# A change to a kernel

A Trainium2 kernel in raw Bass. Each change is traced through the code before it is run; then its result is given, and at the end why.

## The inputs

The reference program's inputs, by name, type and shape:

~~~text
L0_attn_x: float32 [1, 1024, 256]
L0_attn_w_qkv: float32 [256, 768]
L0_attn_w_out: float32 [256, 256]
L0_attn_decay_param: float32 [16]
L0_ffn_router_w: float32 [8, 256]
L0_ffn_w_gate_up: float32 [8, 256, 1024]
L0_ffn_w_down: float32 [8, 512, 256]
L0_ffn_shared_gate_up: float32 [256, 1024]
L0_ffn_shared_down: float32 [512, 256]
~~~

## The kernel

This version passes the check below. Parts that the changes do not touch are left out, as marked.

~~~python
from contextlib import ExitStack
import concourse.bass as bass
from concourse import mybir
ALU = mybir.AluOpType
ACT = mybir.ActivationFunctionType
AX = mybir.AxisListType
F32 = mybir.dt.float32
F32R = mybir.dt.float32r
BF16 = mybir.dt.bfloat16
I32 = mybir.dt.int32
P = 128
HEADS = 16
EPS_LN = 1e-5
EPS_DEN = 1e-6
SLOTS = 144
HS = SLOTS // 2
WARM = 14
def build(nc, x, w_qkv, w_out, decay_param, router_w, w_gate_up, w_down, shared_gate_up, shared_down, out):
    _, T, D = x.shape
    E, _, F2 = w_gate_up.shape
    F = F2 // 2
    NT = T // P
    KC = D // P
    FC = F // P
    NH = T // 512
    TH = NT // NH
    HC = HEADS // KC
    HD = D // HEADS
    TILES = (T + E * (SLOTS - 1)) // SLOTS
    STEPS = (T - 1) // SLOTS
    ROWS = (TILES + 2) * SLOTS
    x_rows = x.rearrange("a (i p) d -> p (a i) d", p=P)
    out_rows = out.rearrange("a (i p) d -> p (a i) d", p=P)
    sorted_rows = nc.dram_tensor("sorted_rows", (ROWS, D), F32, kind="Internal").ap()
    rden_rows = nc.dram_tensor("rden_rows", (NT * D, P), F32, kind="Internal").ap()
    with ExitStack() as ctx:
        def sb(name, shape, dt):
            return ctx.enter_context(nc.sbuf_tensor(name, shape, dt))
        def sem(name):
            return ctx.enter_context(nc.semaphore(name))
        ident = sb("ident", [P, P], F32)
        before = sb("before", [P, P], BF16)
        ones = sb("ones", [P, P], BF16)
        eps = sb("eps", [P, 1], F32)
        root_eps = sb("root_eps", [P, 1], F32)
        head_of = sb("head_of", [P, HC], F32)
        spread = sb("spread", [HEADS, KC, P], F32)
        em = sb("em", [P, E], F32)
        em_int = sb("em_int", [P, E], I32)
        steps_int = sb("steps_int", [P, E, STEPS], I32)
        steps = sb("steps", [P, E, STEPS], F32)
        restart = sb("restart", [P, E, NT], F32)
        ones8 = sb("ones8", [P, E], F32)
        ZK = 16
        ZW = ROWS * D // P // ZK
        zeros = sb("zeros", [P, ZW], F32)
        x_sb = sb("x_sb", [P, NT, D], F32)
        xn = sb("xn", [P, NT, D], F32)
        bn = sb("bn", [P, NT, 6], F32)
        mv = sb("mv", [P, NT, 2], F32)
        ve = sb("ve", [P, NT], F32)
        sd = sb("sd", [P, NT], F32)
        rs = sb("rs", [P, NT], F32)
        rt = sb("rt", [P, NT], F32)
        rstd = sb("rstd", [P, NT], F32)
        shift = sb("shift", [P, NT], F32)
        xT_hi = sb("xT_hi", [P, KC, T], F32R)
        xT_lo = sb("xT_lo", [P, KC, T], F32R)
        router = sb("router", [E, D], F32)
        rT = sb("rT", [P, KC, 2, E], F32R)
        low_logits = sb("low_logits", [P, E, NT], F32)
        logits = sb("logits", [P, E, NT], F32)
        top = sb("top", [P, NT], F32)
        is_top = sb("is_top", [P, E, NT], F32)
        cand = sb("cand", [P, E, NT], F32)
        first = sb("first", [P, NT], F32)
        chosen = sb("chosen", [P, E, NT], BF16)
        upto = sb("upto", [P, E, NT], F32)
        pos = sb("pos", [P, E, NT], F32)
        over = sb("over", [P, E, STEPS], F32)
        tiles_of = sb("tiles_of", [P, E], F32)
        tiles_one = sb("tiles_one", [P, E], F32)
        tiles_upto = sb("tiles_upto", [P, E], F32)
        base = sb("base", [P, E], F32)
        slot = sb("slot", [P, NT], F32)
        slot_row = sb("slot_row", [P, NT], I32)
        plan = sb("plan", [1, E], I32)
        gexp = sb("gexp", [P, NT], F32)
        gone = sb("gone", [P, NT], F32)
        gate = sb("gate", [P, NT], F32)
        wqkv = sb("wqkv", [P, KC, 3 * D], F32)
        wqkv_hi = sb("wqkv_hi", [P, KC, 3 * D], F32R)
# ... lines 93 to 102 left out
        kv_sb = sb("kv_sb", [P, 512], F32)
        q_sb = sb("q_sb", [P, KC, T], F32)
        ksum = sb("ksum", [P, KC, T], F32)
        kvsum = sb("kvsum", [P, KC, T], F32)
        den = sb("den", [P, NT * HEADS], F32)
        rden = sb("rden", [P, NT * HEADS], F32)
# ... lines 109 to 114 left out
        sdn = sb("sdn", [P, FC, D], F32)
        hT_hi = [sb(f"hT_hi{n}", [P, FC, 512], F32R) for n in range(NH)]
        hT_lo = [sb(f"hT_lo{n}", [P, FC, 512], F32R) for n in range(NH)]
        gu = [sb(f"gu{p}", [P, KC, F2], F32) for p in range(2)]
        dn = [sb(f"dn{p}", [P, FC, D], F32) for p in range(2)]
        yT = sb("yT", [P, KC, SLOTS], F32)
        yrow = sb("yrow", [HS, 2, D], F32)
        early = wqkv[:, :, :].rearrange("p c n -> p (c n)")
        xg = early[0:HS, 0:2 * D].rearrange("p (j d) -> p j d", j=2)
        xgT = k_sb[:, 0:KC * SLOTS].rearrange("p (c s) -> p c s", c=KC)
        hr = early[:, 2 * D:2 * D + FC * SLOTS].rearrange("p (f s) -> p f s", f=FC)
        lrow = early[0:2 * E, 0:T].rearrange("p (n t) -> p n t", n=NH)
        second_hi = wqkv_hi[:, :, :].rearrange("p c n -> p (c n)")
        second_lo = wqkv_lo[:, :, :].rearrange("p c n -> p (c n)")
        sdn_hi = second_hi[:, 0:FC * D].rearrange("p (f d) -> p f d", f=FC)
        sdn_lo = second_lo[:, 0:FC * D].rearrange("p (f d) -> p f d", f=FC)
        wout_hi = second_hi[:, FC * D:(FC + KC) * D].rearrange("p (c d) -> p c d", c=KC)
        wout_lo = second_lo[:, FC * D:(FC + KC) * D].rearrange("p (c d) -> p c d", c=KC)
        h_sb = sgu[:, 0, :].rearrange("p (b t) -> p b t", b=2)
        act_sb = rz
        silu_sb = [early[:, 2 * D:].rearrange("p (b t) -> p b t", b=2), rz]
        rspread = ksum
        y_tok = q_sb[:, :, :].rearrange("p c (j d) -> p (c j) d", d=D)
        ps = ctx.enter_context(nc.psum_tensor("ps", [P, 8, 512], F32))
        ROUTE = 6
        logit_ps = ps[:, 7, 0:NT * 2 * E].rearrange("p (i h e) -> p h e i", h=2, e=E)
        rank_ps = ps[:, ROUTE, 128:128 + NT * E]
        count_ps = ps[:, ROUTE, 192:192 + NT * E]
        s_x = [sem(f"s_x{n}") for n in range(2 * NH)]
        s_router = sem("s_router")
        s_dec = sem("s_dec")
        s_wqkv = sem("s_wqkv")
        s_wout = sem("s_wout")
        s_sgu = sem("s_sgu")
        s_sdn = sem("s_sdn")
        s_gu = [sem(f"s_gu{p}") for p in range(2)]
        s_dn = [sem(f"s_dn{p}") for p in range(2)]
        s_zero = sem("s_zero")
        s_const = sem("s_const")
        s_var = sem("s_var")
        s_sd = sem("s_sd")
# ... lines 156 to 167 left out
        s_top = sem("s_top")
        s_gexp = sem("s_gexp")
        s_chosen = sem("s_chosen")
        s_rank = sem("s_rank")
# ... lines 172 to 177 left out
        s_wlo = sem("s_wlo")
        s_dece = sem("s_dece")
        s_dech = sem("s_dech")
        s_decp = sem("s_decp")
        s_qkv = sem("s_qkv")
        s_er = sem("s_er")
        s_kv = sem("s_kv")
        s_q = sem("s_q")
        s_qmin = sem("s_qmin")
        s_qk = sem("s_qk")
        s_den = sem("s_den")
        s_rden = sem("s_rden")
        s_rdT = sem("s_rdT")
        s_rdTc = sem("s_rdTc")
        s_rdram = sem("s_rdram")
        s_spread = sem("s_spread")
        s_att = sem("s_att")
        s_atth = sem("s_atth")
        s_attl = sem("s_attl")
# ... lines 197 to 218 left out
        s_gather = sem("s_gather")
# ... lines 220 to 222 left out
        s_out = sem("s_out")
        s_dve = sem("s_dve")
        block = ctx.enter_context(nc.Block())
        gu_dram = w_gate_up.rearrange("e (c p) n -> e p c n", p=P)
        dn_dram = w_down.rearrange("e (c p) n -> e p c n", p=P)
        gate_bank = [4, 0, 2, 4] + [2, 0, 4, 2]
        def three(o, w_hi, w_lo, m_hi, m_lo, start, stop):
            nc.tensor.matmul(o, w_hi, m_hi, start=start, stop=False)
            nc.tensor.matmul(o, w_hi, m_lo, start=False, stop=False)
            return nc.tensor.matmul(o, w_lo, m_hi, start=False, stop=stop)
        @block.sync
        def _(sp):
            for n in range(2 * NH):
                two = slice(2 * n, 2 * n + 2)
                sp.dma_start(x_sb[:, two, :], x_rows[:, two, :]).then_inc(s_x[n], 16)
            sp.dma_start(router[:, :], router_w).then_inc(s_router, 16)
            sp.dma_start(dec_in[:, :], decay_param.rearrange("(h o) -> h o", o=1)).then_inc(s_dec, 16)
            sp.dma_start(wqkv[:, :, :], w_qkv.rearrange("(c p) n -> p c n", p=P)).then_inc(s_wqkv, 16)
            sp.wait_ge(s_wqkv, 16)
            sp.dma_start(sgu[:, :, :], shared_gate_up.rearrange("(c p) n -> p c n", p=P)).then_inc(s_sgu, 16)
            sp.wait_ge(s_const, 1)
            sp.dma_start(sorted_rows.rearrange("r d -> (r d)").rearrange("(p k w) -> p k w", p=P, k=ZK),
                         zeros[:, :].unsqueeze(1).broadcast_to([P, ZK, ZW])).then_inc(s_zero, 16)
            sp.dma_start(sdn[:, :, :], shared_down.rearrange("(c p) n -> p c n", p=P)).then_inc(s_sdn, 16)
            sp.dma_start(wout[:, :, :], w_out.rearrange("(c p) n -> p c n", p=P)).then_inc(s_wout, 16)
            for e in range(2):
                sp.dma_start(gu[e][:, :, :], gu_dram[e]).then_inc(s_gu[e], 16)
                sp.dma_start(dn[e][:, :, :], dn_dram[e]).then_inc(s_dn[e], 16)
            def refill(i, p):
                done = sp.value_load(plan[0:1, bass.ds(2 * i + p, 1)], min_val=1, max_val=TILES)
                sp.wait_ge(s_gup, 2 * done)
                sp.dma_start(gu[p][:, :, :], gu_dram[bass.ds(2 * i + (p + 2), 1)].rearrange("e p c n -> p (e c) n")).then_inc(s_gu[p], 16)
                sp.wait_ge(s_down, done)
                sp.dma_start(dn[p][:, :, :], dn_dram[bass.ds(2 * i + (p + 2), 1)].rearrange("e p c n -> p (e c) n")).then_inc(s_dn[p], 16)
            sp.wait_ge(s_scatter, 16 * NT)
            sp.wait_ge(s_wlo, 3)
            sp.dma_start(xg, sorted_rows[SLOTS:2 * SLOTS, :].rearrange("(j p) d -> p j d", p=HS)).then_inc(s_xg0, 16)
            sp.wait_ge(s_rdTc, 1)
            sp.dma_start(rden_rows.rearrange("(q d) t -> q d t", d=HD), rdT[:, :].unsqueeze(1).broadcast_to([NT * HEADS, HD, P])).then_inc(s_rdram, 16)
            sp.wait_ge(s_plan, 1)
            with sp.Fori(0, E // 2 - 1) as i:
                for p in range(2):
                    refill(i, p)
            sp.wait_ge(s_rdram, 16)
            for c in range(KC):
                sp.dma_start(rspread[:, c, :].rearrange("p (i t) -> p i t", i=NT),
                             rden_rows.rearrange("(i c p) t -> c p i t", c=KC, p=P)[c]).then_inc(s_spread, 16)
            for i in range(NT):
                sp.wait_ge(s_fin, i + 1)
                sp.dma_start(out_rows[:, i, :], x_sb[:, i, :]).then_inc(s_out, 16)
            sp.wait_ge(s_out, 16 * NT)
        @block.gpsimd
        def _(pool):
            pool.memset(eps[:, :], EPS_LN)
            pool.memset(zeros[:, :], 0.0).then_inc(s_const, 1)
            pool.memset(ident[:, :], 0.0).then_inc(s_const, 1)
            pool.memset(ones[:, :], 1.0).then_inc(s_const, 1)
            pool.memset(head_of[:, :], 1.0).then_inc(s_const, 1)
            pool.memset(spread[:, :, :], 1.0).then_inc(s_const, 1)
            pool.wait_ge(s_const, 5)
            pool.affine_select(out=ident[:, :], in_=ident[:, :], compare_op=ALU.not_equal, fill=1.0,
                               base=0, pattern=[[-1, P]], channel_multiplier=1).then_inc(s_const, 1)
            pool.affine_select(out=before[:, :], in_=ones[:, :], compare_op=ALU.is_gt, fill=0.0,
                               base=0, pattern=[[1, P]], channel_multiplier=-1).then_inc(s_const, 1)
            pool.affine_select(out=head_of[:, :], in_=head_of[:, :], compare_op=ALU.is_ge, fill=0.0,
                               base=0, pattern=[[-HD, HC]], channel_multiplier=1).then_inc(s_const, 1)
            pool.affine_select(out=spread[:, :, :], in_=spread[:, :, :], compare_op=ALU.is_ge, fill=0.0,
                               base=0, pattern=[[P, KC], [1, P]], channel_multiplier=-HD).then_inc(s_const, 1)
            pool.wait_ge(s_const, 9)
            pool.affine_select(out=head_of[:, :], in_=head_of[:, :], compare_op=ALU.is_ge, fill=0.0,
                               base=HD - 1, pattern=[[HD, HC]], channel_multiplier=-1).then_inc(s_const, 1)
            pool.affine_select(out=spread[:, :, :], in_=spread[:, :, :], compare_op=ALU.is_ge, fill=0.0,
                               base=HD - 1, pattern=[[-P, KC], [-1, P]], channel_multiplier=HD).then_inc(s_const, 1)
            pool.iota(em_int[:, :], pattern=[[1, E]], base=-E, channel_multiplier=0).then_inc(s_const, 1)
            pool.iota(steps_int[:, :, :], pattern=[[0, E], [SLOTS, STEPS]], base=SLOTS,
                      channel_multiplier=0).then_inc(s_const, 1)
            pool.memset(restart[:, :, :], 1.0).then_inc(s_const, 1)
            pool.memset(ones8[:, :], 1.0).then_inc(s_const, 1)
            pool.memset(yT[:, :, :], 0.0).then_inc(s_yT, 1)
            pool.memset(yrow[:, :, :], 0.0).then_inc(s_yrow, 1)
            pool.wait_ge(s_const, 15)
            pool.memset(restart[:, :, 0:1], 0.0).then_inc(s_const, 1)
            pool.tensor_copy(em[:, :], em_int[:, :]).then_inc(s_const, 1)
            pool.tensor_copy(steps[:, :, :], steps_int[:, :, :]).then_inc(s_const, 1)
            for k, j in enumerate((1, 2, 0)):
                if k == 0:
                    pool.wait_ge(s_whk, 1)
                else:
                    pool.wait_ge(s_whi, k)
                cols = slice(j * D, (j + 1) * D)
                pool.tensor_tensor(wqkv_lo[:, :, cols], wqkv[:, :, cols], wqkv_hi[:, :, cols].bitcast(F32), ALU.subtract).then_inc(s_wlo, 1)
            for k in range(4):
                pool.wait_ge(s_shi, k + 1)
                c, cols = k // 2, slice((k % 2) * F, (k % 2 + 1) * F)
                pool.tensor_tensor(sgu_lo[:, c, cols], sgu[:, c, cols], sgu_hi[:, c, cols].bitcast(F32), ALU.subtract).then_inc(s_slo, 1)
            pool.wait_ge(s_zero, 16)
            pool.wait_ge(s_yrow, 1)
            pool.dma_start(sorted_rows[0:SLOTS, :].rearrange("(j p) d -> p j d", p=HS), yrow[:, :, :]).then_inc(s_ystore, 16)
            n, c = 0, 1
            pool.wait_ge(s_er, 4)
            pool.tensor_scalar(ez[:, 1, :], ez[:, 1, :], 1.0, None, ALU.min).then_inc(s_qmin, 1)
            pool.wait_ge(s_qmin, 1)
            pool.tensor_tensor(q_sb[:, c, n * 512:(n + 1) * 512], ez[:, 1, :], rz[:, 1, :], ALU.add).then_inc(s_q, 1)
            pool.wait_ge(s_slot, 1)
            for i in range(NT):
                pool.wait_ge(s_xs, i + 1)
                pool.indirect_dma_start(sorted_rows, bass.IndirectOffsetOnAxis(ap=slot_row[:, i:i + 1], axis=0),
                                        xn[:, i, :], None).then_inc(s_scatter, 16)
            pool.wait_ge(s_phi, 2)
            pool.tensor_tensor(wout_lo, wout[:, :, :], wout_hi.bitcast(F32), ALU.subtract).then_inc(s_plo, 1)
            pool.wait_ge(s_plan, 1)
            total = pool.value_load(plan[0:1, E - 1:E], min_val=E, max_val=TILES)
            with pool.Fori(0, total) as t:
                pool.wait_ge(s_xgT, t + 1)
                pool.dma_start(xg, sorted_rows[bass.ds(t * SLOTS + 2 * SLOTS, SLOTS), :].rearrange("(j p) d -> p j d", p=HS)).then_inc(s_xg, 16)
                pool.wait_ge(s_yrow, t + 2)
                pool.dma_start(sorted_rows[bass.ds(t * SLOTS, SLOTS), :].rearrange("(j p) d -> p j d", p=HS), yrow[:, :, :]).then_inc(s_ystore, 16)
            pool.wait_ge(s_yrow, total + 2)
            pool.dma_start(sorted_rows[bass.ds(total * SLOTS, SLOTS), :].rearrange("(j p) d -> p j d", p=HS), yrow[:, :, :]).then_inc(s_ystore, 16)
            pool.wait_ge(s_ystore, 16 * total + 32)
            pool.sem_inc(s_stored, 1)
            pool.wait_ge(s_stored, 1)
            for i in range(NT):
                pool.indirect_dma_start(y_tok[:, i, :], None, sorted_rows,
                                        bass.IndirectOffsetOnAxis(ap=slot_row[:, i:i + 1], axis=0)).then_inc(s_gather, 16)
            pool.wait_ge(s_gather, 16 * NT)
            pool.wait_ge(s_xg, 16 * total)
        @block.scalar
        def _(act):
            A = nc.scalar.activation
            def norm(n):
                act.wait_ge(s_rstd, n + 1)
                for i in (n * TH + 2, n * TH + 3):
                    A(xn[:, i, :], x_sb[:, i, :], ACT.Identity, scale=rstd[:, i:i + 1], bias=shift[:, i:i + 1]).then_inc(s_xna, 1)
            def x_hi(n):
                act.wait_ge(s_xT, TH * (n + 1))
                for c in range(KC):
                    A(xT_hi[:, c, n * 512:(n + 1) * 512], ps[:, 4 + c, :], ACT.Copy).then_inc(s_xhi, 1)
            act.wait_ge(s_const, 1)
            A(root_eps[:, :], eps[:, :], ACT.Sqrt)
            act.wait_ge(s_var, 1)
# ... lines 364 to 376 left out
            def scale_tokens(tiles):
                act.wait_ge(s_xT, NT)
                act.wait_ge(s_slot, 1)
                for i in tiles:
                    A(xn[:, i, :], xn[:, i, :], ACT.Identity, scale=gate[:, i:i + 1]).then_inc(s_xs, 1)
            for a in range(2 * NH):
                if a == 2:
                    act.wait_ge(s_top, 1)
                    A(gexp[:, :], top[:, :], ACT.Exp, scale=-1.0).then_inc(s_gexp, 1)
                for j, t in ((0, 3 * a), (1, 3 * a + 2)):
                    act.wait_ge(s_qkv, t + 1)
                    if a >= 1:
                        act.wait_ge((s_kv, s_q)[j], a)
                    A(ez[:, j, :], ps[:, t % 4, :], ACT.Exp)
                    A(rz[:, j, :], ps[:, t % 4, :], ACT.Relu).then_inc(s_er, 1)
                    if t == 0:
                        x_hi(1)
                    if t == 3:
                        act.wait_ge(s_wlo, 3)
                        act.wait_ge(s_lrow, NH)
                        A(lrow[:, 1, :], ps[0:2 * E, ROUTE, :], ACT.Copy).then_inc(s_lcopy, 1)
                    if t in (8, 9,):
# ... lines 399 to 404 left out
            def sorted_copy(done, bank):
                act.wait_ge(s_xgT, done)
                A(xgT, ps[:, bank, 0:KC * SLOTS].rearrange("p (c s) -> p c s", c=KC), ACT.Copy).then_inc(s_xgc, 1)
            def shared_silu(n):
                for f in range(FC + 1):
# ... lines 410 to 420 left out
                    if n == 1 and f < KC:
                        act.wait_ge(s_att, f + 1)
                        A(att_hi[:, f, :], kvsum[:, f, :], ACT.Copy).then_inc(s_atth, 1)
                    if n == 0 and f == FC:
                        sorted_copy(1, 7)
# ... lines 426 to 431 left out
            shared_silu(0)
            act.wait_ge(s_q, 2 * NH)
            act.wait_ge(s_plan, 1)
            total = act.value_load(plan[0:1, E - 1:E], min_val=E, max_val=TILES)
            with act.Fori(0, total) as t:
                for h in range(2):
                    act.wait_ge(s_gup, 2 * t + (h + 1))
                    A(act_sb[:, h, 0:2 * SLOTS], ps[:, 2 * h, 0:2 * SLOTS], ACT.Silu).then_inc(s_silu, 1)
                sorted_copy(t + 2, 4)
                act.wait_ge(s_down, t + 1)
                A(yT[:, :, :], ps[:, 5:7, 0:SLOTS], ACT.Copy).then_inc(s_yT, 1)
            shared_silu(1)
        @block.vector
        def _(dve):
            steps_done = [0]
            def link(ins):
                steps_done[0] += 1
                ins.then_inc(s_dve, 1)
                dve.wait_ge(s_dve, steps_done[0])
            V = nc.vector
            def statistics(i):
                if i % 2 == 0:
                    dve.wait_ge(s_x[i // 2], 16)
                return V.bn_stats(bn[:, i, :], x_sb[:, i, :])
            def variances(n):
                for i in range(n * TH, (n + 1) * TH):
                    ins = V.bn_aggr(mv[:, i, :], bn[:, i, :])
                ins.then_inc(s_var, 1)
                dve.wait_ge(s_var, n + 1)
                h = slice(n * TH, (n + 1) * TH)
                V.tensor_scalar(ve[:, h], mv[:, h, 1], EPS_LN, None, ALU.add)
            def normalise(n):
                h = slice(n * TH, (n + 1) * TH)
                dve.wait_ge(s_sd, n + 1)
                link(V.reciprocal(rs[:, h], sd[:, h]))
                link(V.scalar_tensor_tensor(rt[:, h], rs[:, h], -0.5, rs[:, h], ALU.mult, ALU.mult))
                link(V.tensor_tensor(rt[:, h], rt[:, h], ve[:, h], ALU.mult))
                link(V.scalar_tensor_tensor(rstd[:, h], rt[:, h], 1.5, rs[:, h], ALU.add, ALU.mult))
                V.scalar_tensor_tensor(shift[:, h], mv[:, h, 0], -1.0, rstd[:, h], ALU.mult, ALU.mult).then_inc(s_rstd, 1)
                for i in (n * TH, n * TH + 1):
                    V.tensor_scalar(xn[:, i, :], x_sb[:, i, :], mv[:, i, 0:1], rstd[:, i:i + 1], ALU.subtract, ALU.mult).then_inc(s_xn, 1)
            def x_lo(n):
                cols = slice(n * 512, (n + 1) * 512)
                for c in range(KC):
                    dve.wait_ge(s_xhi, 2 * n + c + 1)
                    V.tensor_tensor(xT_lo[:, c, cols], ps[:, 4 + c, :], xT_hi[:, c, cols].bitcast(F32), ALU.subtract).then_inc(s_xlo, 1)
            em_b = em[:, :].unsqueeze(2).broadcast_to([P, E, NT])
            flat = "p e i -> p (e i)"
            def choose():
                dve.wait_ge(s_logit, 1)
                link(V.tensor_copy(low_logits[:, :, :], logit_ps[:, 1, :, :]))
                link(V.tensor_tensor(logits[:, :, :], low_logits[:, :, :], logit_ps[:, 0, :, :], ALU.add))
                V.tensor_reduce(top[:, :], logits[:, :, :].rearrange("p e i -> p i e"), AX.X, ALU.max).then_inc(s_top, 1)
                dve.wait_ge(s_top, 1)
                link(V.tensor_tensor(is_top[:, :, :], logits[:, :, :], top[:, :].unsqueeze(1).broadcast_to([P, E, NT]), ALU.is_equal))
                dve.wait_ge(s_const, 18)
                link(V.tensor_tensor(cand[:, :, :], is_top[:, :, :], em_b, ALU.mult))
                link(V.tensor_reduce(first[:, :], cand[:, :, :].rearrange("p e i -> p i e"), AX.X, ALU.min))
                V.tensor_tensor(chosen[:, :, :], em_b, first[:, :].unsqueeze(1).broadcast_to([P, E, NT]), ALU.is_equal).then_inc(s_chosen, 1)
            def place():
                dve.wait_ge(s_rank, 1)
                link(V.tensor_tensor_scan(upto[:, :, :].rearrange(flat), restart[:, :, :].rearrange(flat), count_ps, 0.0, ALU.mult, ALU.add))
                link(V.tensor_tensor(pos[:, :, :].rearrange(flat), upto[:, :, :].rearrange(flat), count_ps, ALU.subtract))
                link(V.tensor_tensor(pos[:, :, :].rearrange(flat), pos[:, :, :].rearrange(flat), rank_ps, ALU.add))
                link(V.tensor_tensor(over[:, :, :], upto[:, :, NT - 1:NT].broadcast_to([P, E, STEPS]), steps[:, :, :], ALU.is_gt))
                link(V.tensor_reduce(tiles_of[:, :], over[:, :, :], AX.X, ALU.add))
                link(V.tensor_scalar(tiles_one[:, :], tiles_of[:, :], 1.0, None, ALU.add))
                link(V.tensor_tensor_scan(tiles_upto[:, :], ones8[:, :], tiles_one[:, :], 0.0, ALU.mult, ALU.add))
                link(V.tensor_tensor(base[:, :], tiles_upto[:, :], tiles_one[:, :], ALU.subtract))
                link(V.scalar_tensor_tensor(pos[:, :, :], base[:, :].unsqueeze(2).broadcast_to([P, E, NT]), float(SLOTS), pos[:, :, :], ALU.mult, ALU.add))
                link(V.tensor_tensor(pos[:, :, :], pos[:, :, :], chosen[:, :, :], ALU.mult))
                link(V.tensor_reduce(slot[:, :], pos[:, :, :].rearrange("p e i -> p i e"), AX.X, ALU.add))
                dve.wait_ge(s_gexp, 1)
                link(V.tensor_scalar(gone[:, :], gexp[:, :], 1.0, None, ALU.add))
                V.reciprocal(gate[:, :], gone[:, :])
                V.tensor_scalar(slot_row[:, :], slot[:, :], float(SLOTS), None, ALU.add).then_inc(s_slot, 1)
                V.tensor_copy(plan[:, :], tiles_upto[0:1, :]).then_inc(s_plan, 1)
            for i in range(TH):
                ins = statistics(i)
            link(ins)
            variances(0)
            normalise(0)
            dve.wait_ge(s_wqkv, 16)
            V.tensor_copy(wqkv_hi[:, :, D:2 * D], wqkv[:, :, D:2 * D]).then_inc(s_whk, 1)
            dve.wait_ge(s_rhi, 1)
            V.tensor_tensor(rT[:, :, 1, :], ps[:, 7, 0:KC * E].rearrange("p (c e) -> p c e", e=E),
                            rT[:, :, 0, :].bitcast(F32), ALU.subtract).then_inc(s_rlo, 1)
            statistics(TH)
            statistics(TH + 1)
            x_lo(0)
            statistics(TH + 2)
            link(statistics(TH + 3))
            variances(1)
            normalise(1)
# ... lines 526 to 528 left out
            dve.wait_ge(s_dece, 1)
            link(V.tensor_scalar(dec_1[:, :], dec_e[:, :], 1.0, None, ALU.add))
            V.reciprocal(dec_h[:, :], dec_1[:, :]).then_inc(s_dech, 1)
            for a in range(2 * NH):
                n, c = a // 2, a % 2
                cols = slice(n * 512, (n + 1) * 512)
                rate = decay[:, c:c + 1].broadcast_to([P, 512])
                dve.wait_ge(s_er, 2 * a + 1)
                link(V.scalar_tensor_tensor(k_sb[:, :], ez[:, 0, :], 1.0, rz[:, 0, :], ALU.min, ALU.add))
                dve.wait_ge(s_qkv, 3 * a + 2)
                V.tensor_tensor(kv_sb[:, :], k_sb[:, :], ps[:, (3 * a + 1) % 4, :], ALU.mult).then_inc(s_kv, 1)
                if a == 0:
                    x_lo(1)
                    dve.wait_ge(s_decp, 1)
                    link(V.tensor_copy(decay[:, :], ps[:, 7, 64:64 + KC]))
                if a == 1:
                    choose()
                V.tensor_tensor_scan(ksum[:, c, cols], rate, k_sb[:, :], ksum[:, c, n * 512 - 1:n * 512] if n else 0.0, ALU.mult, ALU.add)
                if a == 1:
                    place()
                dve.wait_ge(s_kv, a + 1)
                link(V.tensor_tensor_scan(kvsum[:, c, cols], rate, kv_sb[:, :], kvsum[:, c, n * 512 - 1:n * 512] if n else 0.0, ALU.mult, ALU.add))
                if a != 1:
                    dve.wait_ge(s_er, 2 * a + 2)
                    V.scalar_tensor_tensor(q_sb[:, c, cols], ez[:, 1, :], 1.0, rz[:, 1, :], ALU.min, ALU.add).then_inc(s_q, 1)
            def times_q(sums, c, n):
                cols = slice(n * 512, (n + 1) * 512)
                return V.tensor_tensor(sums[:, c, cols], q_sb[:, c, cols], sums[:, c, cols], ALU.mult)
            def shared_hidden(n, f):
                k = n * FC + f
                if f < FC:
                    dve.wait_ge(s_ss, k + 1)
                    dve.wait_ge(s_sg, 2 * k + 2)
                    if k >= 2:
                        dve.wait_ge(s_shl, k - 1)
                    V.tensor_tensor(h_sb[:, k % 2, :], silu_sb[n][:, k % 2, :], ps[:, gate_bank[k] + 1, :], ALU.mult).then_inc(s_sh, 1)
                if f >= 1:
                    dve.wait_ge(s_shh, k)
                    V.tensor_tensor(hT_lo[n][:, f - 1, :], h_sb[:, (k - 1) % 2, :], hT_hi[n][:, f - 1, :].bitcast(F32), ALU.subtract).then_inc(s_shl, 1)
            dve.wait_ge(s_slo, 4)
            dve.wait_ge(s_q, 2 * NH)
            for c in range(KC):
                times_q(ksum, c, 0).then_inc(s_qk, 1)
            shared_hidden(0, 0)
            for c in range(KC):
                times_q(ksum, c, 1).then_inc(s_qk, 1)
            for f in range(1, FC):
                shared_hidden(0, f)
                if f == KC:
                    dve.wait_ge(s_den, 1)
                    link(V.tensor_scalar(den[:, :], ps[:, ROUTE, 0:NT * HEADS], EPS_DEN, None, ALU.max))
                    V.reciprocal(rden[:, :], den[:, :]).then_inc(s_rden, 1)
                if f <= KC:
                    for n in range(NH):
                        ins = times_q(kvsum, f - 1, n)
                    link(ins)
            shared_hidden(0, FC)
            dve.wait_ge(s_phi, 2)
            V.tensor_tensor(sdn_lo, sdn[:, :, :], sdn_hi.bitcast(F32), ALU.subtract).then_inc(s_plo, 1)
            def rows_copy(t):
                dve.wait_ge(s_yback, t + 1)
                dve.wait_ge(s_ystore, 16 * t + 16)
                V.tensor_copy(yrow[:, :, :].rearrange("p j d -> p (j d)"), ps[0:HS, 7, :]).then_inc(s_yrow, 1)
            dve.wait_ge(s_plan, 1)
            total = dve.value_load(plan[0:1, E - 1:E], min_val=E, max_val=TILES)
            with dve.Fori(0, total) as t:
                for h in range(2):
                    dve.wait_ge(s_silu, 2 * t + (h + 1))
                    V.tensor_tensor(hr[:, 2 * h:2 * h + 2, :].rearrange("p f s -> p (f s)"), act_sb[:, h, 0:2 * SLOTS],
                                    ps[:, 2 * h + 1, 0:2 * SLOTS], ALU.mult).then_inc(s_hr, 1)
                    if h == 0:
                        rows_copy(t)
            rows_copy(total)
            dve.wait_ge(s_spread, 16 * KC)
            for c in range(KC):
                V.tensor_tensor(kvsum[:, c, :], kvsum[:, c, :], rspread[:, c, :], ALU.mult).then_inc(s_att, 1)
            for f in range(FC + 1):
                shared_hidden(1, f)
                if f < KC:
                    dve.wait_ge(s_atth, f + 1)
                    V.tensor_tensor(att_lo[:, f, :], kvsum[:, f, :], att_hi[:, f, :].bitcast(F32), ALU.subtract).then_inc(s_attl, 1)
            for i in range(TH):
                dve.wait_ge(s_acc, i + 1)
                V.tensor_tensor(x_sb[:, i, :], x_sb[:, i, :], ps[:, 4 + i, 0:D], ALU.add).then_inc(s_sum, 1)
            dve.wait_ge(s_gather, 16 * NT)
            for i in range(NT):
                if i < TH:
                    dve.wait_ge(s_sum, i + 1)
                V.tensor_tensor(x_sb[:, i, :], x_sb[:, i, :], y_tok[:, i, :], ALU.add).then_inc(s_fin if i < TH else s_sum, 1)
            for i in range(TH, NT):
                dve.wait_ge(s_acc, i + 1)
                dve.wait_ge(s_sum, i + 1)
                V.tensor_tensor(x_sb[:, i, :], x_sb[:, i, :], ps[:, 4 + i % TH, 0:D], ALU.add).then_inc(s_fin, 1)
        @block.tensor
        def _(pe):
            mm = nc.tensor.matmul
            tr = nc.tensor.transpose
            def transpose_tokens(n):
                for j in range(TH):
                    i = n * TH + j
                    if j < 2:
                        pe.wait_ge(s_xn, 2 * n + j + 1)
                    else:
                        pe.wait_ge(s_xna, 2 * n + j - 1)
                    if n and j == 0:
                        pe.wait_ge(s_xlo, 2)
                    for c in range(KC):
                        ins = tr(ps[:, 4 + c, j * P:(j + 1) * P], xn[:, i, c * P:(c + 1) * P], ident[:, :])
                    ins.then_inc(s_xT, 1)
            def router_logits(n):
                pe.wait_ge(s_rlo, 1)
                pe.wait_ge(s_xlo, 2 * n + 2)
                if n:
                    pe.wait_ge(s_lcopy, 1)
                cols = slice(n * 512, (n + 1) * 512)
                both = ps[0:2 * E, ROUTE, :]
                mm(both, rT[:, 0, :, :].rearrange("p h e -> p (h e)"), xT_hi[:, 0, cols], start=True, stop=False)
                for c in range(KC):
                    mm(both[0:E, :], rT[:, c, 0, :], xT_lo[:, c, cols], start=False, stop=False, skip_group_check=True)
                mm(both, rT[:, 1, :, :].rearrange("p h e -> p (h e)"), xT_hi[:, 1, cols], start=False, stop=True).then_inc(s_lrow, 1)
            def transpose_logits():
                pe.wait_ge(s_q, 1)
                pe.wait_ge(s_lcopy, NH)
                for i in range(NT):
                    n, j = i // TH, i % TH
                    ins = tr(ps[:, 7, i * 2 * E:(i + 1) * 2 * E], lrow[:, n, j * P:(j + 1) * P], ident[0:2 * E, 0:2 * E])
                ins.then_inc(s_logit, 1)
            def ranks():
                pe.wait_ge(s_chosen, 1)
                pick = chosen[:, :, :].rearrange("p e i -> p (e i)")
                mm(rank_ps, before[:, :], pick, start=True, stop=True)
                mm(count_ps, ones[:, :], pick, start=True, stop=True).then_inc(s_rank, 1)
            def qkv_tile(t):
                a, j = t // 3, (1, 2, 0)[t % 3]
# ... lines 663 to 678 left out
                def hi_hi():
                    for kc in range(KC):
                        if t == 0:
                            pe.wait_ge(s_xhi, kc + 1)
                        mm(o, wqkv_hi[:, kc, cols], xT_hi[:, kc, rows], start=(kc == 0), stop=False)
                def hi_lo(last):
                    for kc in range(KC):
                        if t == 0:
                            pe.wait_ge(s_xlo, kc + 1)
                        ins = mm(o, wqkv_hi[:, kc, cols], xT_lo[:, kc, rows], start=False, stop=last and kc == KC - 1)
                    return ins
                def lo_hi(last):
                    if t < 3:
                        pe.wait_ge(s_wlo, t + 1)
                    for kc in range(KC):
                        ins = mm(o, wqkv_lo[:, kc, cols], xT_hi[:, kc, rows], start=False, stop=last and kc == KC - 1)
                    return ins
# ... lines 696 to 702 left out
                ins.then_inc(s_qkv, 1)
            def shared_tile(n, f, u, total=None):
                k = n * FC + f
                if k == 0:
                    pe.wait_ge(s_slo, 3 + u)
                if k == 1 and u == 0:
                    pe.wait_ge(s_er, 4 * NH - 1)
                if k == 2 and u == 0:
                    pe.wait_ge(s_er, 4 * NH)
                    pe.wait_ge(s_kv, 2 * NH)
                if f == 3:
                    pe.wait_ge((s_ss, s_sh)[u], k - 2)
# ... lines 715 to 722 left out
            def denominators(tiles):
                pe.wait_ge(s_qk, KC * (max(tiles) // TH + 1))
                for i in tiles:
                    for c in range(KC):
                        col = i * HEADS + c * HC
                        ins = mm(ps[:, ROUTE, col:col + HC], ksum[:, c, i * P:(i + 1) * P], head_of[:, :], start=True, stop=True)
                return ins
            def transpose_sorted(bank, s_load, loaded):
                pe.wait_ge(s_load, loaded)
                for c in range(KC):
                    for j in range(2):
                        col = c * SLOTS + j * HS
                        ins = tr(ps[:, bank, col:col + HS], xg[:, j, c * P:(c + 1) * P], ident[0:HS, 0:HS])
                ins.then_inc(s_xgT, 1)
            def transpose_back(copied):
                pe.wait_ge(s_yT, copied)
                for c in range(KC):
                    for j in range(2):
                        ins = tr(ps[0:HS, 7, j * D + c * P:j * D + (c + 1) * P], yT[:, c, j * HS:(j + 1) * HS], ident[:, :])
                ins.then_inc(s_yback, 1)
            pe.wait_ge(s_const, 3)
            with pe.Fori(0, WARM) as _i:
                mm(ps[:, 0, :], ones[:, :], ones[:, :].unsqueeze(1).broadcast_to([P, 4, P]), start=True, stop=True)
            pe.wait_ge(s_const, 11)
            pe.wait_ge(s_router, 16)
            for c in range(KC):
# ... lines 749 to 771 left out
            def read_end():
                e = len(ends)
                ends.append(pe.value_load(plan[0:1, e:e + 1], min_val=e + 1, max_val=TILES))
# ... lines 775 to 848 left out
_INS = ['L0_attn_x', 'L0_attn_w_qkv', 'L0_attn_w_out', 'L0_attn_decay_param', 'L0_ffn_router_w', 'L0_ffn_w_gate_up',
        'L0_ffn_w_down', 'L0_ffn_shared_gate_up', 'L0_ffn_shared_down']
_OUTS = [((1, 1024, 256), 'float32')]
def kernel(**inputs):
# ... lines 853 to 858 left out
    for name in _INS:
        a = _np.ascontiguousarray(inputs[name])
        arrays[f"in_{name}_dram"] = a
        args.append(nc.dram_tensor(f"in_{name}_dram", a.shape, _mybir.dt.from_np(a.dtype), kind="ExternalInput").ap())
    for i, (shape, dtype) in enumerate(_OUTS):
        dt = _mybir.dt.from_np(_np.dtype(dtype))
        args.append(nc.dram_tensor(f"out_{i}_dram", shape, dt, kind="ExternalOutput").ap())
# ... lines 866 to 869 left out
~~~

## The check

Each version is built for the chip and then run in the instruction-level simulator with its race detector on. The run must end, and the outputs must be finite and agree with the reference within bounds. A version can fail by a data race, a semaphore race, a deadlock, NaN or inf, wrong values, a read of memory that it has not written, or a refusal by the build. The simulator fills memory that was never written with NaN and refuses most reads of bytes that still belong to an earlier tile. The race detector takes semaphore waits and drains, with what follows from them, as order. Queue order serves between TensorE's matmuls and transposes, except in the row-tile case below; on another engine it does not order a compute instruction's write after an earlier compute instruction's read, whatever the distance. It also counts as data races, when nothing orders them, two engines on one PSUM bank and 32-partition quadrant, reads included; two matmuls from different row tiles of one tiling mode into one bank and quadrant; and two Pool instructions in which different Q7 cores both read or both write the same 16 partitions, the cores being counted from each operand's start partition. A wait on an engine's compute instruction covers its earlier compute instructions. Most reads of SBUF or PSUM bytes last written under another tensor's name are refused, padding included.

## Change 1, to the kernel above

~~~diff
--- before.py
+++ after.py
@@ -41,14 +41,15 @@
         ident = sb("ident", [P, P], F32)
         before = sb("before", [P, P], BF16)
         ones = sb("ones", [P, P], BF16)
+        nothing = sb("nothing", [P, P], BF16)
         eps = sb("eps", [P, 1], F32)
         root_eps = sb("root_eps", [P, 1], F32)
         head_of = sb("head_of", [P, HC], F32)
         spread = sb("spread", [HEADS, KC, P], F32)
         em = sb("em", [P, E], F32)
         em_int = sb("em_int", [P, E], I32)
-        steps_int = sb("steps_int", [P, E, STEPS], I32)
-        steps = sb("steps", [P, E, STEPS], F32)
+        steps_int = sb("steps_int", [P, E, STEPS + 1], I32)
+        steps = sb("steps", [P, E, STEPS + 1], F32)
         restart = sb("restart", [P, E, NT], F32)
         ones8 = sb("ones8", [P, E], F32)
         ZK = 16
@@ -68,7 +69,6 @@
         xT_lo = sb("xT_lo", [P, KC, T], F32R)
         router = sb("router", [E, D], F32)
         rT = sb("rT", [P, KC, 2, E], F32R)
-        low_logits = sb("low_logits", [P, E, NT], F32)
         logits = sb("logits", [P, E, NT], F32)
         top = sb("top", [P, NT], F32)
         is_top = sb("is_top", [P, E, NT], F32)
@@ -77,9 +77,8 @@
         chosen = sb("chosen", [P, E, NT], BF16)
         upto = sb("upto", [P, E, NT], F32)
         pos = sb("pos", [P, E, NT], F32)
-        over = sb("over", [P, E, STEPS], F32)
+        over = sb("over", [P, E, STEPS + 1], F32)
         tiles_of = sb("tiles_of", [P, E], F32)
-        tiles_one = sb("tiles_one", [P, E], F32)
         tiles_upto = sb("tiles_upto", [P, E], F32)
         base = sb("base", [P, E], F32)
         slot = sb("slot", [P, NT], F32)
@@ -137,7 +136,7 @@
         y_tok = q_sb[:, :, :].rearrange("p c (j d) -> p (c j) d", d=D)
         ps = ctx.enter_context(nc.psum_tensor("ps", [P, 8, 512], F32))
         ROUTE = 6
-        logit_ps = ps[:, 7, 0:NT * 2 * E].rearrange("p (i h e) -> p h e i", h=2, e=E)
+        logit_ps = ps[:, 7, 0:NT * 2 * E].rearrange("p (i h e) -> p e i h", h=2, e=E)
         rank_ps = ps[:, ROUTE, 128:128 + NT * E]
         count_ps = ps[:, ROUTE, 192:192 + NT * E]
         s_x = [sem(f"s_x{n}") for n in range(2 * NH)]
@@ -184,6 +183,7 @@
         s_kv = sem("s_kv")
         s_q = sem("s_q")
         s_qmin = sem("s_qmin")
+        s_qkv_sum = sem("s_qkv_sum")
         s_qk = sem("s_qk")
         s_den = sem("s_den")
         s_rden = sem("s_rden")
@@ -277,12 +277,13 @@
             pool.memset(zeros[:, :], 0.0).then_inc(s_const, 1)
             pool.memset(ident[:, :], 0.0).then_inc(s_const, 1)
             pool.memset(ones[:, :], 1.0).then_inc(s_const, 1)
+            pool.memset(nothing[:, :], 0.0)
             pool.memset(head_of[:, :], 1.0).then_inc(s_const, 1)
             pool.memset(spread[:, :, :], 1.0).then_inc(s_const, 1)
             pool.wait_ge(s_const, 5)
             pool.affine_select(out=ident[:, :], in_=ident[:, :], compare_op=ALU.not_equal, fill=1.0,
                                base=0, pattern=[[-1, P]], channel_multiplier=1).then_inc(s_const, 1)
-            pool.affine_select(out=before[:, :], in_=ones[:, :], compare_op=ALU.is_gt, fill=0.0,
+            pool.affine_select(out=before[:, :], in_=nothing[:, :], compare_op=ALU.is_gt, fill=-1.0,
                                base=0, pattern=[[1, P]], channel_multiplier=-1).then_inc(s_const, 1)
             pool.affine_select(out=head_of[:, :], in_=head_of[:, :], compare_op=ALU.is_ge, fill=0.0,
                                base=0, pattern=[[-HD, HC]], channel_multiplier=1).then_inc(s_const, 1)
@@ -294,7 +295,7 @@
             pool.affine_select(out=spread[:, :, :], in_=spread[:, :, :], compare_op=ALU.is_ge, fill=0.0,
                                base=HD - 1, pattern=[[-P, KC], [-1, P]], channel_multiplier=HD).then_inc(s_const, 1)
             pool.iota(em_int[:, :], pattern=[[1, E]], base=-E, channel_multiplier=0).then_inc(s_const, 1)
-            pool.iota(steps_int[:, :, :], pattern=[[0, E], [SLOTS, STEPS]], base=SLOTS,
+            pool.iota(steps_int[:, :, :], pattern=[[0, E], [SLOTS, STEPS + 1]], base=0,
                       channel_multiplier=0).then_inc(s_const, 1)
             pool.memset(restart[:, :, :], 1.0).then_inc(s_const, 1)
             pool.memset(ones8[:, :], 1.0).then_inc(s_const, 1)
@@ -303,7 +304,8 @@
             pool.wait_ge(s_const, 15)
             pool.memset(restart[:, :, 0:1], 0.0).then_inc(s_const, 1)
             pool.tensor_copy(em[:, :], em_int[:, :]).then_inc(s_const, 1)
-            pool.tensor_copy(steps[:, :, :], steps_int[:, :, :]).then_inc(s_const, 1)
+            pool.tensor_copy(steps[:, :, 1:], steps_int[:, :, 1:]).then_inc(s_const, 1)
+            pool.memset(steps[:, :, 0:1], -1.0).then_inc(s_const, 1)
             for k, j in enumerate((1, 2, 0)):
                 if k == 0:
                     pool.wait_ge(s_whk, 1)
@@ -328,6 +330,9 @@
                 pool.wait_ge(s_xs, i + 1)
                 pool.indirect_dma_start(sorted_rows, bass.IndirectOffsetOnAxis(ap=slot_row[:, i:i + 1], axis=0),
                                         xn[:, i, :], None).then_inc(s_scatter, 16)
+            pool.wait_ge(s_q, 2 * NH)
+            for c in range(KC):
+                pool.tensor_tensor(kvsum[:, c, :], q_sb[:, c, :], kvsum[:, c, :], ALU.mult).then_inc(s_qkv_sum, 1)
             pool.wait_ge(s_phi, 2)
             pool.tensor_tensor(wout_lo, wout[:, :, :], wout_hi.bitcast(F32), ALU.subtract).then_inc(s_plo, 1)
             pool.wait_ge(s_plan, 1)
@@ -342,6 +347,7 @@
             pool.wait_ge(s_ystore, 16 * total + 32)
             pool.sem_inc(s_stored, 1)
             pool.wait_ge(s_stored, 1)
+            pool.wait_ge(s_qkv_sum, KC)
             for i in range(NT):
                 pool.indirect_dma_start(y_tok[:, i, :], None, sorted_rows,
                                         bass.IndirectOffsetOnAxis(ap=slot_row[:, i:i + 1], axis=0)).then_inc(s_gather, 16)
@@ -444,10 +450,14 @@
         @block.vector
         def _(dve):
             steps_done = [0]
-            def link(ins):
+            def mark(ins):
                 steps_done[0] += 1
                 ins.then_inc(s_dve, 1)
-                dve.wait_ge(s_dve, steps_done[0])
+                return steps_done[0]
+            def need(step):
+                dve.wait_ge(s_dve, step)
+            def link(ins):
+                need(mark(ins))
             V = nc.vector
             def statistics(i):
                 if i % 2 == 0:
@@ -479,31 +489,33 @@
             flat = "p e i -> p (e i)"
             def choose():
                 dve.wait_ge(s_logit, 1)
-                link(V.tensor_copy(low_logits[:, :, :], logit_ps[:, 1, :, :]))
-                link(V.tensor_tensor(logits[:, :, :], low_logits[:, :, :], logit_ps[:, 0, :, :], ALU.add))
+                link(V.tensor_reduce(logits[:, :, :], logit_ps, AX.X, ALU.add))
                 V.tensor_reduce(top[:, :], logits[:, :, :].rearrange("p e i -> p i e"), AX.X, ALU.max).then_inc(s_top, 1)
                 dve.wait_ge(s_top, 1)
                 link(V.tensor_tensor(is_top[:, :, :], logits[:, :, :], top[:, :].unsqueeze(1).broadcast_to([P, E, NT]), ALU.is_equal))
-                dve.wait_ge(s_const, 18)
+                dve.wait_ge(s_const, 19)
                 link(V.tensor_tensor(cand[:, :, :], is_top[:, :, :], em_b, ALU.mult))
                 link(V.tensor_reduce(first[:, :], cand[:, :, :].rearrange("p e i -> p i e"), AX.X, ALU.min))
                 V.tensor_tensor(chosen[:, :, :], em_b, first[:, :].unsqueeze(1).broadcast_to([P, E, NT]), ALU.is_equal).then_inc(s_chosen, 1)
             def place():
                 dve.wait_ge(s_rank, 1)
-                link(V.tensor_tensor_scan(upto[:, :, :].rearrange(flat), restart[:, :, :].rearrange(flat), count_ps, 0.0, ALU.mult, ALU.add))
-                link(V.tensor_tensor(pos[:, :, :].rearrange(flat), upto[:, :, :].rearrange(flat), count_ps, ALU.subtract))
-                link(V.tensor_tensor(pos[:, :, :].rearrange(flat), pos[:, :, :].rearrange(flat), rank_ps, ALU.add))
-                link(V.tensor_tensor(over[:, :, :], upto[:, :, NT - 1:NT].broadcast_to([P, E, STEPS]), steps[:, :, :], ALU.is_gt))
-                link(V.tensor_reduce(tiles_of[:, :], over[:, :, :], AX.X, ALU.add))
-                link(V.tensor_scalar(tiles_one[:, :], tiles_of[:, :], 1.0, None, ALU.add))
-                link(V.tensor_tensor_scan(tiles_upto[:, :], ones8[:, :], tiles_one[:, :], 0.0, ALU.mult, ALU.add))
-                link(V.tensor_tensor(base[:, :], tiles_upto[:, :], tiles_one[:, :], ALU.subtract))
+                up = mark(V.tensor_tensor_scan(upto[:, :, :].rearrange(flat), restart[:, :, :].rearrange(flat), count_ps, 0.0, ALU.mult, ALU.add))
+                dve.wait_ge(s_gexp, 1)
+                one = mark(V.tensor_scalar(gone[:, :], gexp[:, :], 1.0, None, ALU.add))
+                need(up)
+                more = mark(V.tensor_tensor(over[:, :, :], upto[:, :, NT - 1:NT].broadcast_to([P, E, STEPS + 1]), steps[:, :, :], ALU.is_gt))
+                at = mark(V.tensor_tensor(pos[:, :, :].rearrange(flat), upto[:, :, :].rearrange(flat), rank_ps, ALU.add))
+                need(more)
+                own = mark(V.tensor_reduce(tiles_of[:, :], over[:, :, :], AX.X, ALU.add))
+                need(one)
+                V.reciprocal(gate[:, :], gone[:, :])
+                need(own)
+                link(V.tensor_tensor_scan(tiles_upto[:, :], ones8[:, :], tiles_of[:, :], 0.0, ALU.mult, ALU.add))
+                link(V.tensor_tensor(base[:, :], tiles_upto[:, :], tiles_of[:, :], ALU.subtract))
+                need(at)
                 link(V.scalar_tensor_tensor(pos[:, :, :], base[:, :].unsqueeze(2).broadcast_to([P, E, NT]), float(SLOTS), pos[:, :, :], ALU.mult, ALU.add))
                 link(V.tensor_tensor(pos[:, :, :], pos[:, :, :], chosen[:, :, :], ALU.mult))
                 link(V.tensor_reduce(slot[:, :], pos[:, :, :].rearrange("p e i -> p i e"), AX.X, ALU.add))
-                dve.wait_ge(s_gexp, 1)
-                link(V.tensor_scalar(gone[:, :], gexp[:, :], 1.0, None, ALU.add))
-                V.reciprocal(gate[:, :], gone[:, :])
                 V.tensor_scalar(slot_row[:, :], slot[:, :], float(SLOTS), None, ALU.add).then_inc(s_slot, 1)
                 V.tensor_copy(plan[:, :], tiles_upto[0:1, :]).then_inc(s_plan, 1)
             for i in range(TH):
@@ -551,9 +563,9 @@
                 if a != 1:
                     dve.wait_ge(s_er, 2 * a + 2)
                     V.scalar_tensor_tensor(q_sb[:, c, cols], ez[:, 1, :], 1.0, rz[:, 1, :], ALU.min, ALU.add).then_inc(s_q, 1)
-            def times_q(sums, c, n):
+            def q_ksum(c, n):
                 cols = slice(n * 512, (n + 1) * 512)
-                return V.tensor_tensor(sums[:, c, cols], q_sb[:, c, cols], sums[:, c, cols], ALU.mult)
+                V.tensor_tensor(ksum[:, c, cols], q_sb[:, c, cols], ksum[:, c, cols], ALU.mult).then_inc(s_qk, 1)
             def shared_hidden(n, f):
                 k = n * FC + f
                 if f < FC:
@@ -568,20 +580,16 @@
             dve.wait_ge(s_slo, 4)
             dve.wait_ge(s_q, 2 * NH)
             for c in range(KC):
-                times_q(ksum, c, 0).then_inc(s_qk, 1)
+                q_ksum(c, 0)
             shared_hidden(0, 0)
             for c in range(KC):
-                times_q(ksum, c, 1).then_inc(s_qk, 1)
+                q_ksum(c, 1)
             for f in range(1, FC):
                 shared_hidden(0, f)
                 if f == KC:
                     dve.wait_ge(s_den, 1)
                     link(V.tensor_scalar(den[:, :], ps[:, ROUTE, 0:NT * HEADS], EPS_DEN, None, ALU.max))
                     V.reciprocal(rden[:, :], den[:, :]).then_inc(s_rden, 1)
-                if f <= KC:
-                    for n in range(NH):
-                        ins = times_q(kvsum, f - 1, n)
-                    link(ins)
             shared_hidden(0, FC)
             dve.wait_ge(s_phi, 2)
             V.tensor_tensor(sdn_lo, sdn[:, :, :], sdn_hi.bitcast(F32), ALU.subtract).then_inc(s_plo, 1)
@@ -600,6 +608,7 @@
                         rows_copy(t)
             rows_copy(total)
             dve.wait_ge(s_spread, 16 * KC)
+            dve.wait_ge(s_qkv_sum, KC)
             for c in range(KC):
                 V.tensor_tensor(kvsum[:, c, :], kvsum[:, c, :], rspread[:, c, :], ALU.mult).then_inc(s_att, 1)
             for f in range(FC + 1):
~~~

### Trace

**Step 1. Hunks in order.**
- New `nothing` [P,P] BF16; `steps_int`, `steps`, `over` grow to STEPS+1; `low_logits`, `tiles_one` go.
- `logit_ps` view becomes `p e i h`, bank 7.
- New semaphore `s_qkv_sum`.
- Pool: `memset(nothing)` with no increment; `before` built from `nothing` with fill -1; iota base 0; `steps` written in two parts, one more `s_const` increment.
- Pool: `kvsum *= q_sb` after `s_q >= 2*NH`, increments `s_qkv_sum`; the gathers wait for it.
- DVE: `link` split into `mark`/`need`; `choose` sums by `tensor_reduce`, waits `s_const >= 19`; `place` reordered, `count_ps` subtraction dropped.
- DVE: `times_q(kvsum, ...)` and its links removed; wait `s_qkv_sum >= KC` before `kvsum *= rspread`.

**Step 2. Numbers.** T=1024, D=256: NT=8, KC=2, NH=2, TH=4, STEPS=1023//144=7. `count_ps` starts 64 columns after `rank_ps`, consistent with E=8. Space shrinks or grows by a few hundred bytes per partition; no sum needed.

**Step 3. `nothing`: written before read?** The memset has no increment, but `head_of` and `spread` memsets follow it and `pool.wait_ge(s_const, 5)` waits on them. A wait on an engine's compute instruction covers its earlier compute instructions, so the read in `affine_select` is ordered. Adjacent Pool operands all start at partition 0.

**Step 4. `s_const` count.** Increments: 5, +4 = 9, +2 +2 +2 = 15, then `restart`, `em`, `steps[1:]`, `steps[0:1]` = 19. Waits at 5, 9, 11, 15 keep their meaning; 19 is the new total. The two `steps` writes cover disjoint columns, and `steps_int` is covered by the wait at 15. DVE reads `steps` in `place`, after `choose` waited at 19.

**Step 5. Values of the routing.** `affine_select` keeps the input where j−p>0, fills elsewhere. New `before[p,j]` = 0 for j>p, −1 for p≥j. So `rank_ps[j]` = −Σ_{p≥j} chosen = (Σ_{p<j} chosen) − count. Then `upto + rank_ps` = upto − count + old rank, the old `pos`. `steps` = [−1, 144, …, 1008]; `upto > −1` is always 1, so `tiles_of` equals the old `tiles_one`. Count 0 gives 1 tile, count 145 gives 2, as before.

**Step 6. `choose`.** `logit_ps` is [P,8,8,2], reduced along the innermost h into `logits` [P,8,8]: hi+lo as before. One PSUM input, on DVE, after `s_logit`. The `h` step is 8 elements inside the partition row; legal as an element step.

**Step 7. `place` order.** `up`=k+1, `one`=k+2, `more`=k+3, `at`=k+4, `own`=k+5. `over` and `pos` read `upto` after `need(up)`; the reduce reads `over` after `need(more)`; the reciprocal reads `gone` after `need(one)`; the scan reads `tiles_of` after `need(own)`. `need(one)` and `need(at)` wait for values already passed on a semaphore only DVE increments, in FIFO order. `gate` is covered by the later `s_slot` increment. Does the earlier `dve.wait_ge(s_gexp, 1)` close a cycle? ACT issues `gexp` at a=2 after `s_top` and its a=1 work, which needs `s_kv>=1`, `s_q>=1`, `s_qkv>=6`; the old wait stood later in the same `place`, and the steps between feed only DVE. No new cycle arises.

**Step 8. `s_q` increments.** DVE increments at a=0, 2, 3; Pool once for a=1. `s_q>=4` is the full count, so the new Pool wait is met by one set of increments only.

**Step 9. Pool reads and writes `kvsum`.** Writers: `link(V.tensor_tensor_scan(kvsum[:, c, cols], ...))` for a=0..3. At a=3 the scan precedes the `q_sb` instruction carrying the last DVE `s_q` increment. Waiting at 4 covers all four scans, including the a=2 and a=3 reads of `kvsum[:, c, 511:512]`, so Pool's overwrite is ordered after them. `q_sb[:,1,0:512]` is Pool's own write, included in the count. Both operands are SBUF F32, legal on Pool; c=0 and c=1 touch different columns with equal start partitions. Later DVE `kvsum *= rspread` waits `s_qkv_sum>=2`; ACT's `att_hi` copy follows `s_att`.

**Step 10. Deadlock from the Pool wait?** It sits after the scatters, which need `s_xs`, and before `s_phi`. DVE's a=3 needs `s_er>=8`, `s_qkv>=11`, none shown depending on Pool work after the scatters. `s_plo` comes later than before only by two multiplies, and DVE reaches its own `s_plo` increment independently of `s_qkv_sum`.

**Step 11. `q_sb` overwritten by the gathers (`y_tok`).** Readers now: Pool's multiplies, closed by `pool.wait_ge(s_qkv_sum, KC)`; DVE's `q_ksum`. Pool waits `s_yrow >= total+2`, incremented by DVE's `rows_copy(total)`, which comes after all `q_ksum` calls. Covered.

**Step 12. Waits lost with the removed block.** `link(ins)` ran at f=1 and f=2: each waited for all earlier DVE instructions. What leaned on it on DVE?
- `h_sb[:, k%2]` write at k=2 after the read of slot 0 by `hT_lo[0][:,0]`: closed by `dve.wait_ge(s_shl, k - 1)`. At k=3, `s_shl>=2` covers the slot-1 read. ACT's read of the slot is covered since the `hT_lo` step waited `s_shh>=k`.
- `hT_lo` reads `h_sb` written by DVE: through `s_sh`→ACT→`s_shh`.
- `den`, `rden` have no earlier DVE readers; the `den` link at f=2 remains and covers everything before it.
- `hr` write in the loop, on `early[:, 512:512+FC*144]`, overlaps `silu_sb[0]`, read at k=2 (slot 0) and k=3 (slot 1). The k=3 read came after the removed f=2 link already; the k=2 read lies before the kept `den` link. Nothing is lost here.
- `ksum` is rewritten by SP as `rspread` after `s_rdram`←`s_rdTc`←`s_rden`, which follows `q_ksum` on DVE.
- `kvsum` read-after-write at `*= rspread` is replaced by `s_qkv_sum`.

**Step 13. PSUM in `place`.** `count_ps` and `rank_ps` in bank 6 are read after `s_rank`; the last read moves earlier. PE's later `denominators` write waits `s_qk`, after `place`. The PE order, the `s_plo` wait and parts of qkv_tile, shared_tile, shared_silu and finish are left out.

**Step 14. Weighing.** The values of the routing match, the counts agree, and each removed link has a replacement. The riskiest new access is Pool's in-place write of `kvsum` against DVE's scans, closed by `pool.wait_ge(s_q, 2 * NH)` since the a=3 increment follows the last scan; next is the gather over `q_sb`, closed by `pool.wait_ge(s_qkv_sum, KC)`. The forecast is a pass.

Verdict before the run: it passes the check (chance of passing: 80 in 100).

### Result

The version passed the check.

## Why change 1 passed

A near version failed with a data race:

~~~text
RaceCondition: Single-core race (core 0)
WRITE(q_sb) without proper synchronization with prior op READ(q_sb) which is Pool instruction #47, but this WRITE is only synchronized with Pool instructions through #38. The current op is SDMA packets on SWDGE queue 0 (qPoolDynamic) engines 0,1,2,3,4,5,6,7,8,9,10,11,12,13,14,15 (#26 on engine 0).
Prior Instruction I-251 :  PL TensorTensor wait:S[s_q]>=4 out=[dt.float32@kvsum_set:[[2048, 128], [1, 1024]]] in=[dt.float32@q_sb_set:[[2048, 128], [1, 1024]], dt.float32@kvsum_set:[[2048, 128], [1, 1024]]] op=AluOpType.mult  update:S[s_qkv_sum]++1
[cut]
~~~

From that version to this one:

~~~diff
--- before.py
+++ after.py
@@ -348,4 +348,5 @@
             pool.sem_inc(s_stored, 1)
             pool.wait_ge(s_stored, 1)
+            pool.wait_ge(s_qkv_sum, KC)
             for i in range(NT):
                 pool.indirect_dma_start(y_tok[:, i, :], None, sorted_rows,
~~~

The change moves the product of `q_sb` and `kvsum` from DVE to Pool, and `q_sb` is later overwritten: `y_tok` is a view of it, filled by the gathers. In the earlier kernel DVE did these reads before `rows_copy(total)`, so `pool.wait_ge(s_yrow, total + 2)` covered them. That wait no longer reaches the two Pool multiplies, because DVE waits on `s_qkv_sum` only after `rows_copy(total)`.

The deciding rule comes from the check: outside TensorE, queue order does not order a write after an earlier compute instruction's read, whatever the distance. `pool.sem_inc(s_stored, 1)` with its wait did not supply the order either, as the near version's run shows. The line that does is `pool.wait_ge(s_qkv_sum, KC)`: both multiplies increment that semaphore, and KC is 2.

The near version lacks only that line. Its message names the pair: a SWDGE write of `q_sb`, likely a gather, against I-251, the Pool multiply that waits `s_q>=4` and increments `s_qkv_sum`. That read is Pool instruction #47, while the write is synchronized only through #38.

The in-place write of `kvsum` is closed by `pool.wait_ge(s_q, 2 * NH)`: the DVE increment at a=3 follows the last scan. A version without that wait is not run, and neither version is run on the chip.

The trace in hindsight. Step 11 decided it, naming `pool.wait_ge(s_qkv_sum, KC)` as the cover for Pool's reads of `q_sb`; step 9 closed `kvsum`. Step 13 has one false clause, "the last read moves earlier": the last read of bank 6 in `place` is that of `rank_ps`, and in program order it moves later, behind `dve.wait_ge(s_gexp, 1)` and the writes of `gone` and `over`; only the last read of `count_ps` moves earlier. Its conclusion stands, because the `s_qk` increments still come after `place` on DVE. The counts hold on recount: `s_const` 19, `s_q` 4, last step 1008, `s_qkv` 11. Step 14 ranked the gather second, and it is the one risk a run confirms. Steps 10 and 13 rested on left-out lines. So did step 12, for the path through `s_shh`; it left FC unstated, and it closed the k=3 read of `silu_sb[0]` against the `hr` write only by pointing to the earlier kernel. The pass settles these doubts for the simulator: no deadlock and no race.

To carry over. When a compute instruction's read moves to another engine, list every later writer of those bytes, aliased views such as `y_tok` included, and check that each is ordered after the new read by semaphore waits or drains, with what follows from them. A DMA issued later from a compute reader's own queue needs that order too.
